# A change to a kernel

A Trainium2 kernel in Tile. Each change is traced through the code before it is run; then its result is given, and at the end why.

## The inputs

The reference program's inputs, by name, type and shape:

~~~text
L0_attn_x: float32 [2, 2048, 256]
L0_attn_W_attn: float32 [256, 768]
L0_attn_b_attn: float32 [768]
L0_attn_W_proj: float32 [256, 256]
L0_attn_b_proj: float32 [256]
L0_attn_omega: float32 [16, 128]
L0_ffn_Wg: float32 [4, 256]
L0_ffn_bg: float32 [4]
L0_ffn_Wi: float32 [1024, 256]
L0_ffn_Wo: float32 [256, 1024]
L0_ffn_A: float32 [4, 4, 256]
L0_ffn_B: float32 [4, 1024, 4]
L0_c: float32 [2, 256]
L0_wmod: float32 [256, 1536]
~~~

## The kernel

This version passes the check below.

~~~python
import math
from contextlib import ExitStack
import concourse.bass as bass
import concourse.tile as tile
from concourse import mybir
from concourse.masks import make_identity, make_lower_triangular, make_upper_triangular
from concourse._compat import with_exitstack
FP = mybir.dt.float32
AF = mybir.ActivationFunctionType
ALU = mybir.AluOpType
AX = mybir.AxisListType
P = 128
NH = 16
DH = 16
LN_EPS = 1e-5
DEN_EPS = 1e-6
def keep_written_order(tc):
    before = {}
    order = mybir.DependencyInfo(mybir.DependencyClass.NoSync, mybir.DependencyReason.DATA)
    for ins in list(tc.nc.cur_bb.bb.instructions):
        if ins.engine in before:
            tc.add_manual_dep(ins, before[ins.engine].name, order, reason="written order")
        before[ins.engine] = ins
@with_exitstack
def kernel_body(
    ctx: ExitStack,
    tc: tile.TileContext,
    x: bass.AP,
    w_attn: bass.AP,
    b_attn: bass.AP,
    w_proj: bass.AP,
    b_proj: bass.AP,
    omega: bass.AP,
    wgT: bass.AP,
    bg: bass.AP,
    wiT: bass.AP,
    woT: bass.AP,
    aT: bass.AP,
    bT: bass.AP,
    cT: bass.AP,
    wmod: bass.AP,
    out: bass.AP,
):
    nc = tc.nc
    B, T, C = x.shape
    KC = C // P
    M = omega.shape[1]
    E = wgT.shape[1]
    ER = aT.shape[1]
    R_ = ER // E
    F = wiT.shape[1]
    NF = F // P
    TB = 512
    NT = TB // P
    NBLK = T // TB
    NG = 4
    HG = NH // NG
    HW = 2 * DH
    CH = 8
    CG = P // 4
    W0, RHO = ER, ER + 1
    TH = TB // 2
    RG = 4
    assert M == P and KC == 2 and C == NH * DH and ER + 2 <= HW and RG * HW == P
    const = ctx.enter_context(tc.tile_pool(name="const", bufs=1))
    work = ctx.enter_context(tc.tile_pool(name="work", bufs=2))
    dram = ctx.enter_context(
        tc.tile_pool(name="dram", bufs=2, space=bass.MemoryType.DRAM)
    )
    psum = ctx.enter_context(tc.tile_pool(name="psum", bufs=4, space=bass.MemoryType.PSUM))
    def mm_tile(name):
        return psum.tile([P, TB], FP, tag="mm", name=name)
    def side_tile(name):
        return psum.tile([P, TB], FP, tag="side", name=name, bufs=2)
    N = B * NBLK
    st = {}
    def load(i, pieces=1):
        b, blk = divmod(i, NBLK)
        xt = work.tile([P, NT, C], FP, tag="xt", name=f"xt{i}", bufs=5)
        src = x[b, blk * TB : (blk + 1) * TB, :].rearrange("(t p) c -> p t c", p=P)
        n = NT // pieces
        for t in range(0, NT, n):
            nc.sync.dma_start(xt[:, t : t + n, :], src[:, t : t + n, :])
        st[i] = {"x": xt}
    w_sb = const.tile([P, KC, 3 * C], FP, name="w_sb")
    wi_sb = const.tile([P, KC, F], FP, name="wi_sb")
    wga_sb = const.tile([P, KC, E + ER], FP, name="wga_sb")
    bg_bc = const.tile([P, E], FP, name="bg_bc")
    bqk = const.tile([P, 4], FP, name="bqk")
    bv_bc = const.tile([P, C], FP, name="bv_bc")
    lb_sb = const.tile([P, F], FP, name="lb_sb")
    los = [const.tile([P, NT, RG, HW], FP, name=f"los{n}") for n in range(2)]
    om = const.tile([P, M], FP, name="om")
    wp_g = [const.tile([P, KC, C], FP, name=f"wp_g{b}") for b in range(B)]
    wo_g = [const.tile([P, NF, C], FP, name=f"wo_g{b}") for b in range(B)]
    bp_g = [const.tile([P, C], FP, name=f"bp_g{b}") for b in range(B)]
    modT = const.tile([P, 12, B], FP, name="modT")
    scale1 = const.tile([P, 2, KC, B], FP, name="scale1")
    ct_sb = const.tile([P, KC, B], FP, name="ct_sb")
    nc.sync.dma_start(ct_sb, cT.rearrange("(k p) b -> p k b", p=P))
    load(0, NT)
    wm = []
    for n in range(6):
        wm.append(work.tile([P, KC, C], FP, tag="g", name=f"wm{n}", bufs=NF))
    wmv = wmod.rearrange("(k p) n -> p k n", p=P)
    wav = w_attn.rearrange("(k p) n -> p k n", p=P)
    for n in (0, 1):
        nc.scalar.dma_start(wm[n], wmv[:, :, n * C : (n + 1) * C])
    cs = const.tile([P, KC, B], FP, name="cs")
    sig = const.tile([P, KC, B], FP, name="sig")
    nc.scalar.activation(sig, ct_sb, AF.Exp, scale=-1.0)
    nc.scalar.dma_start(bqk, b_attn[0 : 2 * C].rearrange("(c p) -> p c", p=P))
    for n in (1, 0):
        nc.scalar.dma_start(w_sb[:, :, n * C : (n + 1) * C], wav[:, :, n * C : (n + 1) * C])
    nc.vector.memset(om, -0.5)
    nc.vector.tensor_scalar_add(sig, sig, 1.0)
    nc.vector.reciprocal(sig, sig)
    nc.vector.tensor_mul(cs, ct_sb, sig)
    for j in range(HG):
        nc.sync.dma_start(om[2 * DH * j : 2 * DH * j + DH, :], omega)
    nc.sync.dma_start(w_sb[:, :, 2 * C : 3 * C], wav[:, :, 2 * C : 3 * C])
    nc.sync.dma_start(bv_bc, b_attn[2 * C : 3 * C].partition_broadcast(P))
    load(1)
    ident = const.tile([P, P], FP, name="ident")
    make_identity(nc, ident)
    lnm = const.tile([P, 1], FP, name="lnm")
    nc.vector.memset(lnm, -0.5 * math.log(M))
    mhalf = const.tile([P, NT], FP, name="mhalf")
    nc.vector.memset(mhalf, -0.5)
    def twice(ap):
        return ap.rearrange("p (j d) -> p j d", d=DH).unsqueeze(2).to_broadcast([P, HG, 2, DH])
    def halves(ap):
        return ap.rearrange("p (j s d) -> p j s d", s=2, d=DH)
    dup = work.tile([P, 2, P], FP, tag="rho", name="dup", bufs=1)
    for g in range(2):
        nc.gpsimd.tensor_copy(halves(dup[:, g, :]), twice(ident[:, g * P // 2 : (g + 1) * P // 2]))
    second_row = work.tile([P, P], FP, tag="kt", name="second_row")
    nc.vector.memset(halves(second_row[:])[:, :, 0, :], 0.0)
    nc.vector.memset(halves(second_row[:])[:, :, 1, :], 1.0)
    on_second = const.tile([P, 2], FP, name="on_second")
    nc.vector.tensor_mul(second_row, second_row, ident)
    nc.vector.tensor_reduce(on_second[:, 0:1], second_row, AX.X, ALU.add)
    nc.vector.tensor_scalar(on_second[:, 1:2], on_second[:, 0:1], -1.0, 1.0, ALU.mult, ALU.add)
    causal = [const.tile([P, P], FP, name=f"causal{n}") for n in range(2)]
    make_upper_triangular(nc, causal[0], val=1.0, diag=True)
    make_lower_triangular(nc, causal[1], val=1.0, diag=True)
    pa = [psum.tile([P, TB], FP, tag=f"pa{n}", name=f"pa{n}", bufs=1) for n in range(2)]
    spread = const.tile([2 * HW, P], FP, name="spread")
    tie = const.tile([P, E, E], FP, name="tie")
    csb = []
    def constants():
        for n in range(2):
            nc.vector.memset(pa[n], 0.0)
            nc.gpsimd.memset(los[n], 0.0)
        for b in range(B):
            csb.append(work.tile([P, KC, P], FP, tag="r", name=f"csb{b}"))
            nc.vector.tensor_copy(csb[b], cs[:, :, b : b + 1].to_broadcast([P, KC, P]))
        for n, w in ((0, W0), (1, RHO)):
            r0 = n * HW
            nc.vector.tensor_copy(
                spread[r0 : r0 + HW, :],
                ident[r0 : r0 + HW, r0 + w : r0 + w + 1].to_broadcast([HW, P]),
            )
        nc.vector.memset(tie, 0.0)
        for e in range(1, E):
            nc.vector.memset(tie[:, e, 0:e], 1.0)
    def load_more(s):
        if s == 0:
            for n in (3, 4, 2, 5):
                nc.sync.dma_start(wm[n], wmv[:, :, n * C : (n + 1) * C])
        elif s == 1:
            for b in range(B):
                nc.sync.dma_start(wp_g[b], w_proj.rearrange("(k p) n -> p k n", p=P))
                nc.sync.dma_start(bp_g[b], b_proj.partition_broadcast(P))
        elif s == 4:
            nc.sync.dma_start(wga_sb[:, :, 0:E], wgT.rearrange("(k p) n -> p k n", p=P))
            nc.sync.dma_start(wga_sb[:, :, E : E + ER], aT.rearrange("(k p) n -> p k n", p=P))
            nc.sync.dma_start(bg_bc, bg.partition_broadcast(P))
        elif s == 5:
            nc.sync.dma_start(wo_g[0], woT.rearrange("(k p) n -> p k n", p=P))
        elif s == 6:
            for j in range(RG):
                nc.sync.dma_start(lb_sb[HW * j : HW * j + ER, :], bT)
        elif s == 8:
            nc.sync.dma_start(wi_sb, wiT.rearrange("(k p) n -> p k n", p=P))
        elif s == 9:
            nc.sync.dma_start(wo_g[1], woT.rearrange("(k p) n -> p k n", p=P))
    def columns(which):
        pm = mm_tile(f"pm{which}")
        pmv = pm[:, 0 : 4 * B].rearrange("p (n b) -> p n b", b=B)
        for n in range(4):
            for k in range(KC):
                nc.tensor.matmul(
                    pmv[:, n, :],
                    wm[3 * which + n // 2][:, k, (n % 2) * P : (n % 2 + 1) * P],
                    cs[:, k, :],
                    start=(k == 0),
                    stop=(k == KC - 1),
                )
        nc.vector.tensor_copy(modT[:, 6 * which : 6 * which + 4, :], pmv)
        nc.vector.tensor_scalar_add(
            scale1[:, which], modT[:, 6 * which + 2 : 6 * which + 4, :], 1.0
        )
    def gate(b, gi):
        pg = mm_tile(f"pg{b}_{gi}")
        for k in range(KC):
            nc.tensor.matmul(
                pg[:, 0:C], csb[b][:, k, :], wm[2 + 3 * gi][:, k, :],
                start=(k == 0), stop=(k == KC - 1),
            )
        gt2 = work.tile([P, 2, C], FP, tag="rho", name=f"gate{b}_{gi}", bufs=1)
        sgn, row = gt2[:, 0, :], gt2[:, 1, :]
        nc.vector.tensor_scalar(sgn, pg[:, 0:C], 0.0, 2.0, ALU.is_ge, ALU.mult)
        nc.vector.tensor_scalar_add(sgn, sgn, -1.0)
        nc.vector.tensor_mul(row, pg[:, 0:C], sgn)
        nc.vector.scalar_tensor_tensor(row, row, 0.25, sgn, ALU.max, ALU.mult)
        if gi == 0:
            nc.vector.tensor_mul(
                wp_g[b], wp_g[b], row.unsqueeze(1).to_broadcast([P, KC, C])
            )
            nc.vector.tensor_mul(bp_g[b], bp_g[b], row)
        else:
            rows_g[b] = row
    rows_g = {}
    def gate_wo(b, f0, f1):
        for f in range(f0, f1, 2):
            nc.vector.tensor_mul(
                wo_g[b][:, f : f + 2, :], wo_g[b][:, f : f + 2, :],
                rows_g[b].unsqueeze(1).to_broadcast([P, 2, C]),
            )
    def ln_stats(src, nm):
        stats = work.tile([P, NT, 6], FP, tag="stats", name=f"stats{nm}")
        mv = work.tile([P, NT, 2], FP, tag="mv", name=f"mv{nm}")
        for t in range(NT):
            nc.vector.bn_stats(stats[:, t, :], src[:, t, :])
            nc.vector.bn_aggr(mv[:, t, :], stats[:, t, :])
        rstd = work.tile([P, NT], FP, tag="rstd", name=f"rstd{nm}")
        nc.vector.tensor_scalar_add(rstd, mv[:, :, 1], LN_EPS)
        nc.gpsimd.tensor_tensor(rstd, rstd, mhalf, ALU.pow)
        return mv, rstd
    def ln_apply(src, mv, rstd, nm):
        xh = work.tile([P, NT, C], FP, tag="xh", name=f"xh{nm}", bufs=1)
        for t in range(NT):
            nc.vector.tensor_scalar(
                xh[:, t, :], src[:, t, :], mv[:, t, 0:1], rstd[:, t : t + 1],
                ALU.subtract, ALU.mult,
            )
        return xh
    def to_channels(src, dst, b, which, nm):
        for k in range(KC):
            pt = (mm_tile if which else side_tile)(f"pt{nm}_{k}")
            for t in range(NT):
                nc.tensor.transpose(
                    pt[:, t * P : (t + 1) * P], src[:, t, k * P : (k + 1) * P], ident
                )
            parts = ((0, 1), (1, -1)) if which == 0 else ((None, 1),)
            for odd, step in parts:
                out, ins = (
                    ap if odd is None else
                    ap.rearrange("p (a o u) -> p a o u", o=2, u=P)[:, :, odd, :]
                    for ap in (dst[:, k, :], pt[:])
                )
                nc.vector.tensor_scalar(
                    out if step > 0 else out[:, :, ::-1], ins,
                    scale1[:, which, k, b : b + 1],
                    modT[:, 6 * which + k, b : b + 1],
                    ALU.mult, ALU.add,
                )
    def norm1_stats(i):
        st[i]["ln"] = ln_stats(st[i]["x"], f"a{i}")
    def norm1(i):
        s = st[i]
        s["xh"] = ln_apply(s["x"], *s["ln"], f"a{i}")
    def add_bias(i):
        s = st[i]
        nc.gpsimd.tensor_add(
            s["x"], s["x"], bp_g[i // NBLK][:].unsqueeze(1).to_broadcast([P, NT, C])
        )
    def channels1(i):
        s = st[i]
        s["hT"] = work.tile([P, KC, TB], FP, tag="hT", name=f"hT{i}", bufs=1)
        to_channels(s["xh"], s["hT"], i // NBLK, 0, f"a{i}")
        s["feat"], s["qd"] = {}, {}
    def query_key(i, n):
        s = st[i]
        pq = side_tile(f"pq{i}_{n}")
        for k in range(KC):
            nc.tensor.matmul(
                pq, w_sb[:, k, n * P : (n + 1) * P], s["hT"][:, k, :],
                start=(k == 0), stop=(k == KC - 1),
            )
        qs = work.tile([P, 2, TB], FP, tag="qs", name=f"qs{i}_{n}")
        nc.vector.tensor_scalar(
            qs[:, 0, :], pq, bqk[:, n : n + 1], 1.0 / math.sqrt(DH), ALU.add, ALU.mult
        )
        nc.scalar.activation(qs[:, 1, :], qs[:, 0, :], AF.Square)
        qd = dram.tile([2 * HG, 2, DH, TB], FP, tag="qd", name=f"qd{i}_{n}", bufs=4)
        nc.sync.dma_start(qd[:, 0], qs[:, 0, :])
        if i == 0:
            nc.scalar.dma_start(qd[:, 1], qs[:, 1, :])
        else:
            nc.sync.dma_start(qd[:, 1], qs[:, 1, :])
        s["qd"][n] = qd
    def bias_twice():
        pb = mm_tile("pb")
        for g in range(2):
            nc.tensor.matmul(pb[:, 4 * g : 4 * g + 4], dup[:, g, :], bqk, start=True, stop=True)
        st["bias"] = const.tile([P, 2, 4], FP, name="bias_twice")
        nc.vector.tensor_copy(st["bias"], pb[:, 0:8].rearrange("p (g n) -> p g n", n=4))
    def weights_twice(g, side, tag):
        wd = work.tile([P, KC, P], FP, tag=tag, name=f"wd{g}{side}", bufs=2 if tag == "y" else 1)
        c0 = side * C + g * P // 2
        for k in range(KC):
            nc.gpsimd.tensor_copy(halves(wd[:, k, :]), twice(w_sb[:, k, c0 : c0 + P // 2]))
        st["wd", g, side] = wd
    def features_at_once(g, side, tag):
        s = st[0]
        pq = mm_tile(f"pd{g}{side}")
        for k in range(KC):
            nc.tensor.matmul(
                pq, st["wd", g, side][:, k, :], s["hT"][:, k, :],
                start=(k == 0), stop=(k == KC - 1),
            )
        z = work.tile(
            [P, 2, TB], FP, tag=tag, name=f"z{g}{side}", bufs=2 if tag == "qs" else 1
        )
        nc.vector.tensor_scalar(
            z[:, 0, :], pq, st["bias"][:, g, 2 * side : 2 * side + 1], 1.0 / math.sqrt(DH),
            ALU.add, ALU.mult,
        )
        nc.scalar.activation(
            z[:, 1, :], z[:, 0, :], AF.Identity, scale=on_second[:, 0:1], bias=on_second[:, 1:2]
        )
        f = work.tile([P, TB], FP, tag=f"f{side}{g}", name=f"f0_{side}{g}", bufs=1)
        nc.vector.tensor_mul(f, z[:, 0, :], z[:, 1, :])
        s["feat"][side, g] = f
    def reload(i, n, hf):
        side, g = divmod(2 * n + hf, NG)
        f = work.tile([P, TB], FP, tag=f"f{side}{g}", name=f"f{i}_{side}{g}", bufs=1)
        nc.sync.dma_start(f, st[i]["qd"][n][hf * HG : (hf + 1) * HG].rearrange("j s d t -> (j s d) t"))
        st[i]["feat"][side, g] = f
    def values(i, t):
        s = st[i]
        if t == 0:
            s["v"] = work.tile([P, NT, NH, HW], FP, tag="v", name=f"v{i}")
            nc.gpsimd.memset(s["v"][:, :, :, DH:HW], 1.0)
        pv = side_tile(f"pv{i}_{t}")
        for k in range(KC):
            nc.tensor.matmul(
                pv[:, 0:C], s["hT"][:, k, t * P : (t + 1) * P], w_sb[:, k, 2 * C : 3 * C],
                start=(k == 0), stop=(k == KC - 1),
            )
        nc.vector.tensor_add(
            s["v"][:, t, :, 0:DH],
            pv[:, 0:C].rearrange("p (h d) -> p h d", d=DH),
            bv_bc[:].rearrange("p (h d) -> p h d", d=DH),
        )
    S, phi, turned, staged, y = {}, {}, {}, {}, {}
    def features(i, g, side):
        f = st[i]["feat"][side, g]
        pps = []
        for j in range(HG):
            pp = mm_tile(f"pp{i}_{g}{j}{side}")
            rs = slice(2 * DH * j, 2 * DH * (j + 1))
            nc.tensor.matmul(
                pp, om[rs, :], f[rs, :], start=True, stop=True, tile_position=(2 * DH * j, 0)
            )
            pps.append(pp)
        return i, g, side, pps
    def exponentials(i, g, side, pps):
        for j in range(HG):
            ph = work.tile(
                [P, TB], FP, tag=f"phi{side}", name=f"phi{i}_{g}{j}{side}", bufs=2 * HG
            )
            nc.scalar.activation(ph, pps[j], AF.Exp, bias=lnm)
            phi[i, g, side, j] = ph
    def carried(i, t):
        return (i % NBLK, t) != (NBLK - 1, NT - 1)
    def keys(i, g, t, tile):
        if not carried(i, t):
            return
        pk = tile(f"pk{i}_{g}{t}")
        for j in range(HG):
            nc.tensor.transpose(
                pk[:, j * P : (j + 1) * P], phi[i, g, 1, j][:, t * P : (t + 1) * P], ident
            )
        turned[i, g, t] = pk
    def keep_keys(i, g, t):
        if (i, g, t) in turned:
            kt = work.tile([P, HG, M], FP, tag="kt", name=f"kt{i}_{g}{t}")
            nc.scalar.copy(kt[:].rearrange("p h m -> p (h m)"), turned[i, g, t])
            turned[i, g, t] = kt
    def scores(*chunks):
        for j in range(HG):
            for i, g, t in sorted(chunks, key=lambda chunk: chunk[2] % 2):
                t0 = t * P
                for c in range(3, -1, -1) if t % 2 else range(4):
                    q0, q1 = (0, (c + 1) * CG) if t % 2 else (c * CG, P)
                    nc.tensor.matmul(
                        pa[t % 2][c * CG : (c + 1) * CG, j * P + q0 : j * P + q1],
                        phi[i, g, 1, j][:, t0 + c * CG : t0 + (c + 1) * CG],
                        phi[i, g, 0, j][:, t0 + q0 : t0 + q1],
                        start=True, stop=True,
                    )
    def mask(i, g, t):
        am = work.tile([P, HG, P], FP, tag="am", name=f"am{i}_{g}{t}")
        nc.vector.tensor_mul(
            am, pa[t % 2][:].rearrange("p (h q) -> p h q", h=HG),
            causal[t % 2][:].unsqueeze(1).to_broadcast([P, HG, P]),
        )
        staged[i, g, t] = am
    def outputs(i, g, ts):
        sums, ys = (side_tile(f"{nm}{i}_{g}{ts[0]}") for nm in ("ps", "py"))
        rows = [slice(j * HW, (j + 1) * HW) for j in range(HG)]
        v = st[i]["v"]
        before, added = [], []
        for t in ts:
            ps, kt = sums[:, (t % 2) * P : (t % 2 + 1) * P], turned.pop((i, g, t), None)
            before.append(None if i % NBLK == 0 and t == 0 else S[g])
            if kt is None:
                continue
            for j in range(HG):
                for c in range(4):
                    cg = slice(c * CG, (c + 1) * CG)
                    nc.tensor.matmul(
                        ps[cg, rows[j]], kt[:, j, cg], v[:, t, g * HG + j, :],
                        start=True, stop=True,
                    )
            S[g] = work.tile([P, P], FP, tag=f"S{g}", name=f"S{i}_{g}{t}", bufs=3)
            added.append((S[g], ps, before[-1]))
        for new, ps, old in added:
            if old is None:
                nc.vector.tensor_copy(new, ps)
            else:
                nc.vector.tensor_add(new, ps, old)
        if ts[0] == 0:
            y[g] = work.tile([P, TB], FP, tag="y", name=f"y{i}_{g}")
        for t, state in zip(ts, before):
            tok = slice(t * P, (t + 1) * P)
            py, am = ys[:, (t % 2) * P : (t % 2 + 1) * P], staged.pop((i, g, t))
            for j in range(HG):
                nc.tensor.matmul(
                    py[rows[j], :], v[:, t, g * HG + j, :], am[:, j, :],
                    start=True, stop=state is None,
                )
            if state is not None:
                for j in range(HG):
                    nc.tensor.matmul(
                        py[rows[j], :], state[:, rows[j]], phi[i, g, 0, j][:, tok],
                        start=False, stop=True,
                    )
        for t in ts:
            tok, py = slice(t * P, (t + 1) * P), ys[:, (t % 2) * P : (t % 2 + 1) * P]
            nc.scalar.copy(y[g][:, tok][:, ::-1] if t % 2 else y[g][:, tok], py)
        if ts[-1] == NT - 1:
            if g == 0:
                st[i]["ydr"] = dram.tile([NG, HG, 2, DH, TB], FP, tag="ydr", name=f"ydr{i}")
            nc.sync.dma_start(st[i]["ydr"][g].rearrange("j s d t -> (j s d) t"), y[g])
    def divide_load(i):
        s = st[i]
        den = work.tile([P, TB // CH], FP, tag="den", name=f"den{i}")
        nc.sync.dma_start(
            den, s["ydr"][:, :, 1, 0, :].rearrange("g j (c t) -> (g j) c t", c=CH)
        )
        num = work.tile([P, KC, TB], FP, tag="num", name=f"num{i}", bufs=1)
        for k in range(KC):
            nc.sync.dma_start(
                num[:, k, :],
                s["ydr"][2 * k : 2 * k + 2, :, 0].rearrange("g j d t -> (g j) d t"),
            )
        s["den"], s["yT"] = den, num
    def divide_invert(i):
        s = st[i]
        den = s["den"]
        nc.vector.tensor_scalar_add(den, den, DEN_EPS)
        nc.vector.reciprocal(den, den)
        rdr = dram.tile([NH, TB], FP, tag="rdr", name=f"rdr{i}")
        nc.sync.dma_start(rdr[:].rearrange("h (c t) -> (h c) t", c=CH), den)
        inv = work.tile([P, KC, TB], FP, tag="xh", name=f"inv{i}", bufs=1)
        for k in range(KC):
            nc.sync.dma_start(
                inv[:, k, :],
                rdr[k * 8 : (k + 1) * 8, :].unsqueeze(1).to_broadcast([8, DH, TB]),
            )
        s["inv"] = inv
    def divide(i):
        s = st[i]
        for k in range(KC):
            nc.vector.tensor_mul(s["yT"][:, k, :], s["yT"][:, k, :], s["inv"][:, k, :])
    def project(i, t0, t1):
        s = st[i]
        for t in range(t0, t1):
            po = side_tile(f"po{i}_{t}")
            for k in range(KC):
                nc.tensor.matmul(
                    po[:, 0:C], s["yT"][:, k, t * P : (t + 1) * P], wp_g[i // NBLK][:, k, :],
                    start=(k == 0), stop=(k == KC - 1),
                )
            nc.vector.tensor_add(s["x"][:, t, :], po[:, 0:C], s["x"][:, t, :])
    def norm2_stats(i):
        st[i]["ln"] = ln_stats(st[i]["x"], f"f{i}")
    def norm2(i):
        st[i]["xh"] = ln_apply(st[i]["x"], *st[i]["ln"], f"f{i}")
    def channels2(i):
        h2 = work.tile([P, KC, TB], FP, tag="h2", name=f"h2_{i}", bufs=1)
        to_channels(st[i]["xh"], h2, i // NBLK, 1, f"f{i}")
        st[i]["h2"] = h2
    def router(i):
        s = st[i]
        pr = side_tile(f"pr{i}")
        prv = pr[:, 0 : NT * (E + ER)].rearrange("p (t n) -> p t n", n=E + ER)
        for t in range(NT):
            for k in range(KC):
                for c in range(4):
                    t0 = t * P + c * CG
                    nc.tensor.matmul(
                        prv[c * CG : (c + 1) * CG, t, :],
                        s["h2"][:, k, t0 : t0 + CG], wga_sb[:, k, :],
                        start=(k == 0), stop=(k == KC - 1),
                    )
        lo = work.tile([P, NT, E, R_], FP, tag="lo", name=f"lo{i}")
        nc.vector.tensor_copy(
            lo[:].rearrange("p t e r -> p t (e r)"), prv[:, :, E : E + ER]
        )
        sc = work.tile([P, NT, E], FP, tag="sc", name=f"sc{i}")
        nc.vector.tensor_add(
            sc, prv[:, :, 0:E], bg_bc[:].unsqueeze(1).to_broadcast([P, NT, E])
        )
        red = work.tile([P, NT, 1], FP, tag="red", name=f"red{i}")
        nc.vector.tensor_reduce(red, sc, AX.X, ALU.max)
        nc.vector.tensor_tensor(sc, sc, red[:].to_broadcast([P, NT, E]), ALU.subtract)
        nc.scalar.activation(sc, sc, AF.Exp)
        s["lo"], s["sc"] = lo, sc
    def choose(i):
        s = st[i]
        lo, sc = s["lo"], s["sc"]
        tot = work.tile([P, NT, 1], FP, tag="tot", name=f"tot{i}")
        nc.vector.tensor_reduce(tot, sc, AX.X, ALU.add)
        nc.vector.reciprocal(tot, tot)
        nc.vector.tensor_mul(sc, sc, tot[:].to_broadcast([P, NT, E]))
        other = sc[:].unsqueeze(2).to_broadcast([P, NT, E, E])
        own = sc[:].unsqueeze(3).to_broadcast([P, NT, E, E])
        gt = work.tile([P, NT, E, E], FP, tag="gt", name=f"gt{i}")
        eq = work.tile([P, NT, E, E], FP, tag="eq", name=f"eq{i}")
        nc.vector.tensor_tensor(gt, other, own, ALU.is_gt)
        nc.vector.tensor_tensor(eq, other, own, ALU.is_equal)
        nc.vector.tensor_mul(eq, eq, tie[:].unsqueeze(1).to_broadcast([P, NT, E, E]))
        nc.vector.tensor_add(gt, gt, eq)
        rank = work.tile([P, NT, E], FP, tag="rank", name=f"rank{i}")
        nc.vector.tensor_reduce(rank, gt, AX.X, ALU.add)
        sel = work.tile([P, 2, NT, E], FP, tag="sel", name=f"sel{i}")
        for sl in range(2):
            nc.vector.scalar_tensor_tensor(
                sel[:, sl], rank, float(sl), sc, ALU.is_equal, ALU.mult
            )
        wt = work.tile([P, 2, NT, 1], FP, tag="wt", name=f"wt{i}")
        nc.vector.tensor_reduce(wt[:, :, :, 0], sel, AX.X, ALU.add)
        is2 = work.tile([P, NT, E], FP, tag="is2", name=f"is2{i}")
        nc.vector.tensor_scalar(is2, rank, 1.0, None, ALU.is_equal)
        nc.vector.tensor_mul(sel[:, 1], is2, wt[:, 0].to_broadcast([P, NT, E]))
        nc.vector.tensor_tensor(sel[:, 1], sel[:, 1], sel[:, 0], ALU.subtract)
        for n in range(2):
            nc.vector.tensor_mul(
                los[n][:, :, 0, 0:ER].rearrange("p t (e r) -> p t e r", r=R_),
                lo, sel[:, n].unsqueeze(3).to_broadcast([P, NT, E, R_]),
            )
        nc.vector.tensor_copy(los[0][:, :, 0, W0 : W0 + 1], wt[:, 0])
        inv = work.tile([P, NT, 1], FP, tag="iw", name=f"iw{i}")
        nc.vector.reciprocal(inv, wt[:, 0])
        nc.vector.tensor_mul(los[0][:, :, 0, RHO : RHO + 1], wt[:, 1], inv)
        for n in range(2):
            nc.vector.tensor_copy(
                los[n][:, :, 1:RG, 0 : RHO + 1],
                los[n][:, :, 0:1, 0 : RHO + 1].to_broadcast([P, NT, RG - 1, RHO + 1]),
            )
    def low_rank(i):
        s = st[i]
        s["lT"] = []
        for n in range(2):
            pl = mm_tile(f"pl{i}_{n}")
            for t in range(NT):
                nc.tensor.transpose(
                    pl[:, t * P : (t + 1) * P],
                    los[n][:, t].rearrange("p j r -> p (j r)"), ident,
                )
            lT = work.tile([P, TB], FP, tag=f"lT{n}", name=f"lT{i}_{n}", bufs=1)
            nc.scalar.copy(lT, pl)
            s["lT"].append(lT)
    def weigh(i):
        s = st[i]
        pw = []
        for n in range(2):
            pw.append(mm_tile(f"pw{i}_{n}"))
            rs = slice(HW * n, HW * (n + 1))
            nc.tensor.matmul(
                pw[n], spread[rs, :], s["lT"][0][rs, :],
                start=True, stop=True, tile_position=(HW * n, 0),
            )
        for k in range(KC):
            nc.vector.tensor_mul(s["h2"][:, k, :], s["h2"][:, k, :], pw[0])
        rho = work.tile([P, TB], FP, tag="rho", name=f"rho{i}", bufs=1)
        nc.scalar.copy(rho, pw[1])
        s["rho"], s["g"], s["unit"] = rho, {}, {}
    def low_step(s, n, banks, f0, ts):
        for j, ph in enumerate(banks):
            rs = slice(HW * j, HW * j + ER)
            nc.tensor.matmul(
                ph, lb_sb[rs, (f0 + j) * P : (f0 + j + 1) * P], s["lT"][n][rs, ts],
                start=False, stop=True, skip_group_check=True, tile_position=(HW * j, 0),
            )
    def hidden(i, u, banks=None):
        s = st[i]
        f0, t0 = RG * (u % 2), TH * (u // 2)
        ts = slice(t0, t0 + TH)
        banks = [b[:, 0:TH] for b in banks or [mm_tile(f"ph{i}_{u}{j}") for j in range(RG)]]
        for j, ph in enumerate(banks):
            f = f0 + j
            for k in range(KC):
                nc.tensor.matmul(
                    ph, wi_sb[:, k, f * P : (f + 1) * P], s["h2"][:, k, ts],
                    start=(k == 0), stop=False, skip_group_check=True,
                )
        s["unit"][u] = (banks, f0, ts)
    def first(i, u):
        s = st[i]
        banks, f0, ts = s["unit"][u]
        low_step(s, 0, banks, f0, ts)
        r = [
            work.tile([P, 2, TH], FP, tag="r", name=f"r{i}_{u}{n}") for n in range(2)
        ]
        for j, ph in enumerate(banks):
            nc.scalar.activation(r[j // 2][:, j % 2, :], ph, AF.Relu)
        s["unit"][u] = (banks, f0, ts, r)
    def second(i, u):
        s = st[i]
        banks, f0, ts, r = s["unit"].pop(u)
        low_step(s, 1, banks, f0, ts)
        for j, ph in enumerate(banks):
            f = f0 + j
            if f not in s["g"]:
                s["g"][f] = work.tile([P, TB], FP, tag="g", name=f"g{i}_{f}", bufs=NF)
            g = s["g"][f][:, ts]
            nc.vector.scalar_tensor_tensor(g, ph, 0.0, s["rho"][:, ts], ALU.max, ALU.mult)
            nc.gpsimd.tensor_add(g, g, r[j // 2][:, j % 2, :])
    def finish(i, t, tile=side_tile):
        s = st[i]
        po = tile(f"pf{i}_{t}")
        for f in range(NF):
            nc.tensor.matmul(
                po[:, 0:C], s["g"][f][:, t * P : (t + 1) * P], wo_g[i // NBLK][:, f, :],
                start=(f == 0), stop=(f == NF - 1),
            )
        nc.vector.tensor_add(s["x"][:, t, :], po[:, 0:C], s["x"][:, t, :])
    def store(i):
        b, blk = divmod(i, NBLK)
        nc.sync.dma_start(
            out[b, blk * TB : (blk + 1) * TB, :].rearrange("(t p) c -> p t c", p=P),
            st.pop(i)["x"],
        )
    def finish_last(i, t, f0, f1, banks={}):
        b, blk = divmod(i, NBLK)
        s = st[i]
        if f0 == 0:
            banks[t] = mm_tile(f"pf{i}_{t}")
        po = banks[t][:, 0:C]
        for f in range(f0, f1):
            nc.tensor.matmul(
                po, s["g"][f][:, t * P : (t + 1) * P], wo_g[b][:, f, :],
                start=(f == 0), stop=(f == NF - 1), skip_group_check=True,
            )
        if f1 == NF:
            nc.vector.tensor_add(s["x"][:, t, :], po, s["x"][:, t, :])
            r0 = blk * TB + t * P
            nc.sync.dma_start(out[b, r0 : r0 + P, :], s["x"][:, t, :])
    norm1_stats(0)
    columns(0)
    norm1(0)
    for g, side, tag in ((0, 1, "y"), (0, 0, "y"), (1, 1, "lT0"), (1, 0, "lT1")):
        weights_twice(g, side, tag)
    channels1(0)
    bias_twice()
    features_at_once(0, 1, "qs")
    features_at_once(0, 0, "qs")
    features_at_once(1, 1, "num")
    exponentials(*features(0, 0, 1))
    features_at_once(1, 0, "h2")
    constants()
    values(0, 0)
    exponentials(*features(0, 0, 0))
    query_key(0, 3)
    query_key(0, 1)
    for n, hf in ((3, 0), (1, 0), (3, 1), (1, 1)):
        reload(0, n, hf)
    values(0, 1)
    scores((0, 0, 0), (0, 0, 1))
    mask(0, 0, 0)
    mask(0, 0, 1)
    exponentials(*features(0, 1, 1))
    norm1_stats(1)
    PAIRS = NG * NT // 2
    def run_full(i, k, turn):
        a, p, q = i + 1, i - 1, i - 2
        late = a == N
        unit = None
        if (q >= 0 and k < 3) or (p >= 0 and k == 7):
            unit = (q, k + 1) if k < 3 else (p, 0)
        n = ({1: 2, 2: 0, 3: 3, 7: 1} if i == 0 else {0: 2, 1: 0, 2: 3, 7: 1}).get(k)
        if i == 0 and k == 0:
            values(0, 2)
            values(0, 3)
        if a < N and k == (i == 0):
            channels1(a)
        turned_here = (i, k) in ((0, 1), (1, 0), (1, 4))
        if turned_here:
            turn(mm_tile if k < 2 else side_tile)
        if p >= 0 and k == 3:
            project(p, 0, NT)
            norm2_stats(p)
        if q >= 0:
            t = ({4: 2, 5: 3} if late else {4: 0, 5: 1, 6: 2, 7: 3}).get(k)
            if t is not None:
                finish(q, t)
                if t == 3:
                    store(q)
        if p >= 0:
            if k == 4:
                channels2(p)
            elif k == 6 and q >= 0:
                low_rank(p)
        t = ({4: 0, 5: 1, 6: 2, 7: 3} if i == 0 else {0: 0, 1: 1, 2: 2, 7: 3}).get(k)
        if p >= 0 and k == 7:
            if q < 0:
                query_key(a, n)
                low_rank(p)
                values(a, t)
            weigh(p)
            if q < 0:
                turn(side_tile)
                turned_here, n, t = True, None, None
        if unit and k == 0:
            hidden(*unit)
        if a < N and n is not None:
            query_key(a, n)
        if unit and k:
            hidden(*unit)
        if unit:
            first(*unit)
        if late and k in (1, 2):
            finish(q, k - 1)
        if a < N and t is not None:
            values(a, t)
        if i == 0:
            if k in (4, 5):
                gate(k - 4, 0)
            elif k == 6:
                columns(1)
        elif i == 1 and k in (1, 4):
            gate(k // 4, 1)
        if not turned_here:
            turn(side_tile if unit else mm_tile)
        if unit:
            second(*unit)
    def amid(i, k):
        a, p = i + 1, i - 1
        if 0 <= p < N:
            if k == 0:
                divide_invert(p)
            elif k == 1:
                divide(p)
            elif k == 3:
                norm2(p)
        if a < N:
            for kk, n, hf in (
                (2, 2, 0), (2, 2, 1), (3, 0, 0), (3, 0, 1), (4, 3, 0), (4, 3, 1), (7, 1, 0), (7, 1, 1),
            ):
                if kk == k:
                    reload(a, n, hf)
        if i == 1:
            if 1 <= k <= 6:
                gate_wo((k - 1) // 3, *((0, 4), (4, 6), (6, 8))[(k - 1) % 3])
    def behind(i, k):
        a, p = i + 1, i - 1
        if 0 <= p < N and k == 5:
            choose(p)
        if i + 2 < N:
            if k == 1:
                load(i + 2)
            elif k == 5:
                norm1_stats(i + 2)
            elif k == 6:
                norm1(i + 2)
        if a < N and k == 6:
            if i == 0:
                add_bias(0)
            add_bias(a)
        if i < N and k == PAIRS - 1:
            divide_load(i)
    def chunk_at(n):
        i, n = divmod(n, NG * NT)
        return i, *divmod(n, NT)
    TOTAL = N * NG * NT
    for i in range(N):
        for k in range(PAIRS):
            n = (i * PAIRS + k) * 2
            g, t = k // 2, 2 * (k % 2)
            def turn(tile):
                for one in (t, t + 1):
                    keys(i, g, one, tile)
                for one in (t, t + 1):
                    keep_keys(i, g, one)
            run_full(i, k, turn)
            if k == 5 and i:
                router(i - 1)
            following = [chunk_at(m) for m in (n + 2, n + 3)] if n + 2 < TOTAL else []
            if following:
                scores(*following)
            outputs(i, g, (t, t + 1))
            gi, gg = divmod(n // NT + 1 + k % 2, NG)
            if gi < N:
                exponentials(*features(gi, gg, k % 2))
            for chunk in following:
                mask(*chunk)
            amid(i, k)
            if i == 0 and k == 0:
                norm1(1)
            if i == 0:
                load_more(2 * k)
                load_more(2 * k + 1)
            behind(i, k)
    p, q = N - 1, N - 2
    def other_set(name):
        return pa + [side_tile(f"{name}{n}") for n in range(2)]
    hidden(q, 1, other_set("last1"))
    first(q, 1)
    divide_invert(p)
    hidden(q, 2)
    second(q, 1)
    first(q, 2)
    hidden(q, 3, other_set("last3"))
    second(q, 2)
    first(q, 3)
    finish(q, 0, mm_tile)
    second(q, 3)
    divide(p)
    project(p, 0, NT)
    norm2_stats(p)
    norm2(p)
    finish(q, 1)
    channels2(p)
    finish(q, 2)
    router(p)
    choose(p)
    finish(q, 3)
    store(q)
    low_rank(p)
    weigh(p)
    hidden(p, 0)
    first(p, 0)
    hidden(p, 1, other_set("end1"))
    second(p, 0)
    first(p, 1)
    hidden(p, 2)
    second(p, 1)
    first(p, 2)
    hidden(p, 3, other_set("end3"))
    second(p, 2)
    first(p, 3)
    finish_last(p, 0, 0, NF)
    second(p, 3)
    finish_last(p, 1, 0, NF)
    for f0 in (0, RG):
        for t in (2, 3):
            finish_last(p, t, f0, f0 + RG)
    keep_written_order(tc)
def kernel(**inputs):
    import numpy as _np
    import concourse.bacc as _bacc
    import concourse.tile as _tile
    from concourse import mybir as _mybir
    from concourse.bass_utils import run_bass_kernel_spmd as _run
    a = {k: _np.asarray(v) for k, v in inputs.items()}
    lora_a, lora_b = a["L0_ffn_A"], a["L0_ffn_B"]
    laid = {
        "x": a["L0_attn_x"],
        "w_attn": a["L0_attn_W_attn"],
        "b_attn": a["L0_attn_b_attn"],
        "w_proj": a["L0_attn_W_proj"],
        "b_proj": a["L0_attn_b_proj"],
        "omega": a["L0_attn_omega"],
        "wgT": a["L0_ffn_Wg"].T,
        "bg": a["L0_ffn_bg"],
        "wiT": a["L0_ffn_Wi"].T,
        "woT": a["L0_ffn_Wo"].T,
        "aT": lora_a.reshape(-1, lora_a.shape[-1]).T,
        "bT": lora_b.transpose(0, 2, 1).reshape(-1, lora_b.shape[1]),
        "cT": a["L0_c"].T,
        "wmod": a["L0_wmod"],
    }
    nc = _bacc.Bacc("TRN2", target_bir_lowering=False, num_devices=1)
    arrays, args = {}, []
    for name, v in laid.items():
        v = _np.ascontiguousarray(v)
        arrays[f"in_{name}_dram"] = v
        args.append(
            nc.dram_tensor(
                f"in_{name}_dram", v.shape, _mybir.dt.from_np(v.dtype), kind="ExternalInput"
            ).ap()
        )
    shape = a["L0_attn_x"].shape
    args.append(
        nc.dram_tensor("out_0_dram", shape, _mybir.dt.float32, kind="ExternalOutput").ap()
    )
    with _tile.TileContext(nc) as tc:
        kernel_body(tc, *args)
    r = _run(nc, [arrays], core_ids=[0])
    return r.results[0]["out_0_dram"]
~~~

## The check

Each version is built for the chip and then run in the instruction-level simulator with its race detector on. The run must end, and the outputs must be finite and agree with the reference within bounds. A version can fail by a data race, a semaphore race, a deadlock, NaN or inf, wrong values, a read of memory that it has not written, or a refusal by the build. The simulator fills memory that was never written with NaN and refuses most reads of bytes that still belong to an earlier tile. Tile gives a tile its slot at its first write; tiles of one tag take their slots in the order in which the code first writes them, while other ready work may be reordered; a deadlock over slots is found when the kernel is built. The race detector takes semaphore waits and drains, with what follows from them, as order. Queue order serves between TensorE's matmuls and transposes, except in the row-tile case below; on another engine it does not order a compute instruction's write after an earlier compute instruction's read, whatever the distance. It also counts as data races, when nothing orders them, two engines on one PSUM bank and 32-partition quadrant, reads included; two matmuls from different row tiles of one tiling mode into one bank and quadrant; and two Pool instructions in which different Q7 cores both read or both write the same 16 partitions, the cores being counted from each operand's start partition. A wait on an engine's compute instruction covers its earlier compute instructions. Most reads of SBUF or PSUM bytes last written under another tensor's name are refused, padding included.

## Change 1, to the kernel above

~~~diff
--- before.py
+++ after.py
@@ -56,6 +56,7 @@
     NG = 4
     HG = NH // NG
     HW = 2 * DH
+    VW = DH + 1
     CH = 8
     CG = P // 4
     W0, RHO = ER, ER + 1
@@ -412,10 +413,12 @@
     def outputs(i, g, ts):
         sums, ys = (side_tile(f"{nm}{i}_{g}{ts[0]}") for nm in ("ps", "py"))
         rows = [slice(j * HW, (j + 1) * HW) for j in range(HG)]
+        cols = [slice(j * VW, (j + 1) * VW) for j in range(HG)]
         v = st[i]["v"]
         before, added = [], []
         for t in ts:
-            ps, kt = sums[:, (t % 2) * P : (t % 2 + 1) * P], turned.pop((i, g, t), None)
+            s0 = (t % 2) * P
+            ps, kt = sums[:, s0 : s0 + HG * VW], turned.pop((i, g, t), None)
             before.append(None if i % NBLK == 0 and t == 0 else S[g])
             if kt is None:
                 continue
@@ -423,10 +426,10 @@
                 for c in range(4):
                     cg = slice(c * CG, (c + 1) * CG)
                     nc.tensor.matmul(
-                        ps[cg, rows[j]], kt[:, j, cg], v[:, t, g * HG + j, :],
+                        ps[cg, cols[j]], kt[:, j, cg], v[:, t, g * HG + j, 0:VW],
                         start=True, stop=True,
                     )
-            S[g] = work.tile([P, P], FP, tag=f"S{g}", name=f"S{i}_{g}{t}", bufs=3)
+            S[g] = work.tile([P, HG * VW], FP, tag=f"S{g}", name=f"S{i}_{g}{t}", bufs=3)
             added.append((S[g], ps, before[-1]))
         for new, ps, old in added:
             if old is None:
@@ -446,8 +449,8 @@
             if state is not None:
                 for j in range(HG):
                     nc.tensor.matmul(
-                        py[rows[j], :], state[:, rows[j]], phi[i, g, 0, j][:, tok],
-                        start=False, stop=True,
+                        py[j * HW : j * HW + VW, :], state[:, cols[j]], phi[i, g, 0, j][:, tok],
+                        start=False, stop=True, tile_position=(0, j * HW),
                     )
         for t in ts:
             tok, py = slice(t * P, (t + 1) * P), ys[:, (t % 2) * P : (t % 2 + 1) * P]
~~~

### Trace

1. The hunks, in order.
- Hunk 1: adds `VW = DH + 1` = 17.
- Hunk 2: adds `cols[j]` = 0:17, 17:34, 34:51, 51:68; `ps` becomes `sums[:, s0 : s0 + 68]` with `s0` = 0 or 128 in the "side" PSUM tile `ps…`.
- Hunk 3: the state matmul writes `ps[cg, cols[j]]` from moving operand `v[:, t, h, 0:17]`; tiles of tag `S{g}` shrink from [128, 128] to [128, 68], still `bufs=3`.
- Hunk 4: the accumulating matmul writes `py[32j : 32j+17, :]` from stationary `state[:, cols[j]]`, with `start=False, stop=True` and an explicit `tile_position=(0, 32j)`.

2. The state matmul, shapes. `kt[:, j, cg]` is [128 tokens, 32 features], so K=128, M=32. `v[:, t, h, 0:17]` is [128, 17], N=17. The output `ps[cg, cols[j]]` is [32, 17] at partitions 0, 32, 64, 96. For j=1, t odd, the columns are 128+17 = 145 to 162, byte offset 580, a multiple of 4, which suits fp32. The last write (j=3, t odd) ends at column 128+68 = 196, inside the 512 columns of the bank. The Trainium skill, "PSUM — Partial Sum Buffer", notes that non-contiguous patterns slow matmuls; each run here is contiguous, and the pair rule for odd counts concerns 1- and 2-byte transposes only, while this is an fp32 matmul.

3. Is every moving column written? `values` has `nc.gpsimd.memset(s["v"][:, :, :, DH:HW], 1.0)` for columns 16:32 and `tensor_add` into `s["v"][:, t, :, 0:DH]` for columns 0:16. So `0:VW` covers 16 values and one column of ones, both under the name `v{i}`. The new read is a subset of the old read `v[:, t, h, :]`.

4. Does the evacuation read unwritten PSUM? For each t with a `kt`, j=0..3 and c=0..3 fill partitions 0:128 and columns s0 to s0+68. `tensor_copy(new, ps)` and `tensor_add(new, ps, old)` read exactly that [128, 68] view. Each of these matmuls has `start=True, stop=True`; a later start clears the bits of the bank and quadrant but leaves the data, so the earlier columns survive until read. With t even at 0:68 and t odd at 128:196 the two regions are disjoint.

5. The state chain by hand.
- i=0, g=0, ts=(0,1): t=0 gives `before=[None]`, creates `S0_00`; t=1 gives `before=[None, S0_00]`, creates `S0_01`. Then copy into `S0_00`, and `S0_01 = ps + S0_00`.
- ts=(2,3): `before=[S0_01, S0_02]`, with `S0_02` and `S0_03` created.
- Last block of a batch, ts=(2,3): `carried(i, 3)` is false, `kt` is None, `before` takes the state from t=2 and nothing is added.
- First block of the next batch, t=0: `before` is None, a plain copy.
All of `new`, `ps`, `old` are [128, 68] and each `S` tile is written whole before a read. At most three tiles of a tag are needed together (old, t, t+1), matching `bufs=3`; the count of tiles and the order of their first writes are unaltered, so no slot wait is added. SBUF use falls from 512 to 272 bytes a slot before padding.

6. The accumulating matmul, shapes and position. Stationary `state[:, cols[j]]` is [128 features, 17], K=128, M=17, starting at partition 0 and byte 68·j. Moving `phi[i, g, 0, j][:, tok]` is [128, 128] from partition 0. Output is 17 partitions from 0, 32, 64, 96. The Trainium skill, "TensorE: Matmul & The Clock Gate", states that the row position must equal the operands' SBUF start partition and the column position the output's PSUM start partition, at 0/32/64/96. `(0, j * HW)` meets both. Seventeen columns fit one 32-column strip, so j=3 covers partitions 96:113 within the fourth quadrant. The builder's own test of `tile_position` for M=17 is not printed, so nothing is inferred from it.

7. Are the written-bits set where the add lands? For ts=(2,3), t=2: four matmuls `py[rows[j], :]` with `start=True` write columns 0:128 of quadrant j, clearing that quadrant's bits over the bank and setting them on columns 0:128. The four `start=False` matmuls follow directly and add onto partitions 32j:32j+17, columns 0:128, where the bits are set. Only then does t=3 start on columns 128:256 and clear the bits again; t=2 has finished accumulating. Matmuls start and complete in program order on TensorE, and `keep_written_order` pins the written order. For ts=(0,1) in a first block, t=0 has `stop=True` on the first matmul and no second part.

8. Does the group on the other 15 partitions stay open? The first matmul covers 32 partitions with `stop=state is None`, false here; the closing one names 17. Partitions 32j+17 to 32j+32 thus have no matmul with `stop=True` naming them, and this call has no `skip_group_check=True`. On the chip `last_mm` has no observable effect, bits are kept per quadrant and column, and partitions of a written quadrant that a matmul does not name keep their data. The stop falls in the same bank and quadrant as the start, for each j. How the group check counts partitions is not printed; the Trainium skill does not say. This remains a risk without a line that shows a refusal.

9. What do those 15 rows hold, and who reads them? They hold `ones · am`, the in-chunk denominator without the carried part: finite, and written under the name `py…` by the first matmul. `nc.scalar.copy(y[g][:, tok]…, py)` reads all 128 partitions, all written. The store lays `y[g]` out as `(j s d) t`: row 32j+16 is s=1, d=0. `divide_load` reads `s["ydr"][:, :, 1, 0, :]` for the denominator and `s["ydr"][…, :, 0]` for the numerator, rows 32j to 32j+16. Those are rows 32j to 32j+16 inclusive, the 17 rows that the new matmul completes. Rows s=1, d=1..15 reach DRAM and are read by no line.

10. Values. State column 17j+d is the sum over tokens of phi_k times v_d for d<16, and column 17j+16 the sum of phi_k. Output row 32j+d receives column 17j+d times phi_q, the same products as before for d=0..16. Token reversal for odd t acts on columns and is untouched.

11. Ordering. All matmuls into `ps…` and `py…` have K=128 from partition 0, so they share one row tile; column tiles write disjoint quadrants, and queue order serves. No instruction is added or removed. `sums` and `ys` are two live tiles in separate banks; VectorE reads `sums` after both t are written, ScalarE reads `ys` after all its matmuls, and Tile places waits per bank for these cross-engine pairs. The VectorE write of `S` and the TensorE read of `state[:, cols[j]]` overlap in the same tile and get a wait.

12. Weighing. No read of unwritten bytes, no new slot demand, no race and no altered value in a consumed row was found. The riskiest new access is the 17-partition `start=False` matmul into `py[j * HW : j * HW + VW, :]`; its accumulation is closed by the preceding `py[rows[j], :]` matmul with `start=True`, and its incomplete neighbours by `s["ydr"][:, :, 1, 0, :]`, which takes only d=0. A refusal over the partly closed group or the explicit tile position is possible but shown by no printed line. The version is expected to pass.

Verdict before the run: it passes the check (chance of passing: 80 in 100).

### Result

The version passed the check. It also gave the right result on a Trainium2 chip.

## Why change 1 passed

A near version read memory that it had not written, or went out of bounds:

~~~text
RuntimeError: Attempt to read data for psum tensor py0_00_443 (id: 32) accessed memory that's potentially conflicting with
  - pv0_3_392 (line 75, id: 28)
~~~

From that version to this one:

~~~diff
--- before.py
+++ after.py
@@ -344,6 +344,6 @@
         s = st[i]
         if t == 0:
-            s["v"] = work.tile([P, NT, NH, VW], FP, tag="v", name=f"v{i}")
-            nc.gpsimd.memset(s["v"][:, :, :, DH:VW], 1.0)
+            s["v"] = work.tile([P, NT, NH, HW], FP, tag="v", name=f"v{i}")
+            nc.gpsimd.memset(s["v"][:, :, :, DH:HW], 1.0)
         pv = side_tile(f"pv{i}_{t}")
         for k in range(KC):
@@ -413,5 +413,5 @@
     def outputs(i, g, ts):
         sums, ys = (side_tile(f"{nm}{i}_{g}{ts[0]}") for nm in ("ps", "py"))
-        rows = [slice(j * HW, j * HW + VW) for j in range(HG)]
+        rows = [slice(j * HW, (j + 1) * HW) for j in range(HG)]
         cols = [slice(j * VW, (j + 1) * VW) for j in range(HG)]
         v = st[i]["v"]
@@ -427,5 +427,5 @@
                     cg = slice(c * CG, (c + 1) * CG)
                     nc.tensor.matmul(
-                        ps[cg, cols[j]], kt[:, j, cg], v[:, t, g * HG + j, :],
+                        ps[cg, cols[j]], kt[:, j, cg], v[:, t, g * HG + j, 0:VW],
                         start=True, stop=True,
                     )
@@ -445,10 +445,10 @@
                 nc.tensor.matmul(
                     py[rows[j], :], v[:, t, g * HG + j, :], am[:, j, :],
-                    start=True, stop=state is None, tile_position=(0, j * HW),
+                    start=True, stop=state is None,
                 )
             if state is not None:
                 for j in range(HG):
                     nc.tensor.matmul(
-                        py[rows[j], :], state[:, cols[j]], phi[i, g, 0, j][:, tok],
+                        py[j * HW : j * HW + VW, :], state[:, cols[j]], phi[i, g, 0, j][:, tok],
                         start=False, stop=True, tile_position=(0, j * HW),
                     )
~~~

The change narrows only the carried state to `VW` = 17 columns a head. The easiest place to break was the evacuation `nc.scalar.copy(..., py)`, which reads all 128 partitions of `ys`, while the new `start=False` matmul names only 4 × 17 = 68. What keeps it right is `rows = [slice(j * HW, (j + 1) * HW) ...]` with the 32-wide stationary `v[:, t, g * HG + j, :]`: the `start=True` matmuls into `py[rows[j], :]` write 4 × 32 = 128 partitions under the tile's own name. `divide_load` then takes only the 17 completed rows of each head.

The near version had `slice(j * HW, j * HW + VW)` for `rows` and a `v` of width `VW`, so 15 partitions a quadrant, 60 in all, were never written under `py0_00`. Their bytes were still those of `pv0_3`, an earlier tile of tag "side". The message names these two tensors but no instruction; the reader is the ScalarE copy, since no other line of the kernel reads `py`.

The rule is the checker's, borne out by the message: most reads of bytes last written under another tensor's name are refused, this copy's included, even where no later line uses the values. The near version on a chip: not run.

The trace in hindsight. Step 9 decided it: the copy reads all 128 partitions of `py`, and the first matmul writes them all. Step 9 is loosely worded once: "the numerator, rows 32j to 32j+16" reads as 17 rows, whereas s=0 is 16 rows, 32j to 32j+15, and the denominator is row 32j+16; the total of 17 is right. Steps 6 and 8 left open two checks whose lines are not printed: `tile_position=(0, j * HW)` with M=17, and a group started on 32 partitions and stopped on 17 without `skip_group_check`. The check accepted both, and the chip run gave the right result, which also bears out the written-bit argument of step 7.

To carry over. When a matmul's output into a PSUM tile is narrowed to fewer partitions, check that the copy that evacuates the tile reads only bytes last written under that tile's name, including rows whose values are later dropped.
